# A change to a kernel

A Trainium2 kernel in Tile for eight cores. Each change is traced through the code before it is run; then its result is given, and at the end why.

## The inputs

From the reference program:

~~~python
kernel_name = 'mk_xattn_ffn_d2_seqx_r4_96589d'
~~~

The reference program's inputs, by name, type and shape, before any split over the cores:

~~~text
x: bfloat16 [4, 1024, 256]
ctx_1024: bfloat16 [4, 77, 256]
L0_xattn_Wq: bfloat16 [256, 256]
L0_xattn_bq: bfloat16 [256]
L0_xattn_Wk: bfloat16 [256, 256]
L0_xattn_bk: bfloat16 [256]
L0_xattn_Wv: bfloat16 [256, 256]
L0_xattn_bv: bfloat16 [256]
L0_xattn_Wo: bfloat16 [256, 256]
L0_xattn_bo: bfloat16 [256]
L0_ffn_gate: bfloat16 [256, 8]
L0_ffn_W1: bfloat16 [8, 256, 512]
L0_ffn_b1: bfloat16 [8, 512]
L0_ffn_W2: bfloat16 [8, 512, 256]
L0_ffn_b2: bfloat16 [8, 256]
L1_xattn_Wq: bfloat16 [256, 1024]
L1_xattn_Wk: bfloat16 [256, 1024]
L1_xattn_Wv: bfloat16 [256, 1024]
L1_xattn_Wo: bfloat16 [1024, 256]
L1_xattn_bo: bfloat16 [256]
L1_xattn_q_gamma: bfloat16 [64]
L1_xattn_q_beta: bfloat16 [64]
L1_xattn_k_gamma: bfloat16 [64]
L1_xattn_k_beta: bfloat16 [64]
L1_ffn_gate_w: bfloat16 [8, 256]
L1_ffn_w1: bfloat16 [8, 256, 1024]
L1_ffn_b1: bfloat16 [8, 1024]
L1_ffn_w2: bfloat16 [8, 1024, 256]
L1_ffn_b2: bfloat16 [8, 256]
~~~

## The kernel

This version passes the check below. Parts that the changes do not touch are left out, as marked.

~~~python
import concourse.bass as bass
import concourse.tile as tile
from concourse import mybir, replica_groups
from concourse.libnrt import PhysicalAddress
from contextlib import ExitStack
ACT = mybir.ActivationFunctionType
ALU = mybir.AluOpType
AX = mybir.AxisListType
F32 = mybir.dt.float32
BF = mybir.dt.bfloat16
GROUP = [list(range(8))]
def input_shard_spec():
# ... lines 13 to 16 left out
class Task:
    def __init__(self, gen, prio, after=(), lat=0.0):
        self.gen, self.prio, self.after, self.lat = gen, prio, list(after), lat
        self.ready, self.done = 0.0, None
def run_tasks(tasks):
    now = 0.0
    left = list(tasks)
    while left:
        best, soon = None, None
        for k in left:
            if any(a.done is None for a in k.after):
                continue
            r = max([k.ready] + [a.done + k.lat for a in k.after])
            if r <= now and (best is None or k.prio < best.prio):
                best = k
            if soon is None or r < soon:
                soon = r
        if best is None:
            now = soon
            continue
        try:
            pe, lat = next(best.gen)
            now += pe
            best.ready = now + lat
        except StopIteration:
            best.done = max(now, best.ready)
            left.remove(best)
def kernel(tc, ins, outs):
    nc = tc.nc
    out = outs[0]
    V, S, G, T = nc.vector, nc.scalar, nc.gpsimd, nc.tensor
    P = 128
    SC = 77
    with ExitStack() as es:
        cst = es.enter_context(tc.sbuf_pool(name="cst", bufs=1))
        wk = es.enter_context(tc.sbuf_pool(name="wk", bufs=2))
        xp = es.enter_context(tc.sbuf_pool(name="xp", bufs=4))
        hp = es.enter_context(tc.sbuf_pool(name="hp", bufs=3))
        p1 = es.enter_context(tc.psum_pool(name="p1", bufs=4))
# ... lines 56 to 62 left out
        ident = cst.tile([P, P], BF, name="ident")
        G.memset(ident[:], 0.0)
        G.affine_select(out=ident[:], in_=ident[:], compare_op=ALU.not_equal, fill=1.0, base=0,
                        pattern=[[-1, P]], channel_multiplier=1)
        xr = cst.tile([P, 4, 256], BF, name="xr", tag="xr")
# ... lines 68 to 77 left out
        wv0 = w0[:, 2]
# ... lines 79 to 87 left out
        bv0, bo0, bo1 = brow[:, 0, :], brow[:, 1, :], brow[:, 2, :]
# ... lines 89 to 91 left out
        for i, n in enumerate(["q_gamma", "q_beta", "k_gamma", "k_beta"]):
            nc.sync.dma_start(out=rows[96 + i:97 + i, :].rearrange("a (c d) -> a c d", c=2),
                              in_=ins["L1_xattn_" + n].rearrange("(a c d) -> a c d", a=1, c=1).broadcast_to((1, 2, 64)))
# ... lines 95 to 102 left out
        wo0 = w0[:, 3]
        nc.sync.dma_start(out=wo0, in_=ins["L0_xattn_Wo"].rearrange(kd, p=P))
# ... lines 105 to 110 left out
            nc.sync.dma_start(out=w10[:, e:e + 2], in_=ins["L0_ffn_W1"][e:e + 2].rearrange("e (k p) n -> p e k n", p=P))
            nc.sync.dma_start(out=w20[:, e:e + 2], in_=ins["L0_ffn_W2"][e:e + 2].rearrange("e (k p) n -> p e k n", p=P))
        load_ffn0(0)
        w11 = cst.tile([P, 8, 2, 1024], BF, name="w11")
# ... lines 115 to 120 stand in the diff
        V.memset(mk8[:], 1.0)
        G.affine_select(out=mk8[:], in_=mk8[:], compare_op=ALU.is_ge, fill=0.0, base=0,
                        pattern=[[-16, 8]], channel_multiplier=1)
        G.affine_select(out=mk8[:], in_=mk8[:], compare_op=ALU.is_ge, fill=0.0, base=15,
                        pattern=[[16, 8]], channel_multiplier=-1)
        def rstd(var_ap, np_, n, scale=1.0, name="rs"):
            v = wk.tile([P, 16], F32, name=name + "v", tag="rsv", bufs=3)
            r = wk.tile([P, 16], F32, name=name, tag="rs", bufs=3)
            V.tensor_scalar(out=v[0:np_, 0:n], in0=var_ap, scalar1=scale, scalar2=1e-5, op0=ALU.mult, op1=ALU.add)
            G.tensor_tensor(out=r[0:np_, 0:n], in0=v[0:np_, 0:n], in1=nhalf[0:np_, 0:n], op=ALU.pow)
            return r
        def ln_half(xh, xT, name, xn=None):
            mv = wk.tile([P, 2, 2], F32, name="mv", tag="mv")
            for i in range(2):
                st = wk.tile([P, 6], F32, name="st", tag="st")
                V.bn_stats(out=st[:], in_=xh[:, i, :])
# ... lines 137 to 143 stand in the diff
            yield 0.0, 3.0
            pt = p1.tile([P, 2, 256], BF, name="pt", tag="a")
            for k in range(2):
                for i in range(2):
                    T.transpose(pt[:, k, i * P:(i + 1) * P], xn[:, i, k * P:(k + 1) * P], ident[:])
            S.copy(out=xT[:], in_=pt[:])
            yield 0.25, 0.8
        def drain(g):
            for _ in g:
                pass
        wrm = wk.tile([P, 512], BF, name="wrm", tag="tT", bufs=2)
        V.memset(wrm[:], 0.0)
        def warm(n):
            pw = p2.tile([P, 512], F32, name="pw", tag="up")
            for _ in range(n):
                T.matmul(pw[:], lhsT=wrm[:, 0:P], rhs=wrm[:], start=True, stop=True)
        warm(5)
        blockA = ExitStack()
        stat = cst.tile([P, 2, 10], F32, name="stat")
        V.memset(stat[:], 1.0)
        peer = cst.tile([P, 2, 10], F32, name="peer")
        ccA = blockA.enter_context(tc.collective(replica_groups=GROUP, alternate_barrier_sems=True, shared_outs=[peer[:]], sems=1))
        xT0 = [wk.tile([P, 2, 256], BF, name=f"xT0{h}", tag="xT", bufs=4) for h in range(2)]
        lg = [ln_half(xr[:, 2 * h:2 * h + 2], xT0[h], "a0") for h in range(2)]
        next(lg[0])
        pc = p1.tile([P, 4], BF, name="pc", tag="a")
        T.transpose(pc[:], rowa[:], ident[0:4, 0:4])
        cols0 = cst.tile([P, 4], F32, name="cols0")
        pcx = p1.tile([P, 2, 80], BF, name="pcx", tag="a")
        for k in range(2):
            T.transpose(pcx[:, k, 0:SC], ctx[:, k * P:(k + 1) * P], ident[0:SC, 0:SC])
        cT = cst.tile([P, 2, SC], BF, name="cT")
        S.copy(out=cT[:], in_=pcx[:, :, 0:SC])
        S.copy(out=cols0[:], in_=pc[:])
        S.mul(out=cols0[:, 0:2], in_=cols0[:, 0:2], mul=0.25)
        next(lg[0])
        next(lg[1])
        cTr = cst.tile([P, 2, 17, SC], BF, name="cTr", tag="cTr")
# ... lines 182 to 193 left out
        M = cst.tile([P, 10, 16], F32, name="M")
        G.memset(M[:], 1.0)
        G.affine_select(out=M[:], in_=M[:], compare_op=ALU.is_ge, fill=0.0, base=0,
                        pattern=[[128, 10], [-77, 16]], channel_multiplier=1)
        G.affine_select(out=M[:], in_=M[:], compare_op=ALU.is_ge, fill=0.0, base=76,
                        pattern=[[-128, 10], [77, 16]], channel_multiplier=-1)
        qT = wk.tile([P, 2, 512], BF, name="qT0", tag="tT", bufs=2)
        for j in range(2):
# ... lines 202 to 206 left out
            S.activation(out=qT[:, j, :], in_=pq[:], func=ACT.Identity, bias=cols0[:, j:j + 1], scale=0.25)
        NR = [128, 128, 128, 128, 104]
        E0a = cst.tile([P, 2, 5, 512], BF, name="E0", tag="Z")
        E0 = [E0a[:, j] for j in range(2)]
        for j in range(2):
            for t in range(5):
                n = NR[t]
                c = j * 5 + t
                ps = p1.tile([P, 512], F32, name="ps", tag="a")
                T.matmul(ps[0:n, :], lhsT=kbd[:, j].rearrange("p h s -> p (h s)")[:, t * P:t * P + n],
                         rhs=qT[:, j, :], start=True, stop=True)
                V.tensor_reduce(out=stat[0:n, 0, c:c + 1], in_=ps[0:n, :], axis=AX.X, op=ALU.max, negate=True)
                S.activation(out=E0[j][0:n, t, :], in_=ps[0:n, :], func=ACT.Exp, bias=stat[0:n, 0, c:c + 1],
                             accum_out=stat[0:n, 1, c:c + 1])
        me_of = {}
        for c in range(128):
            pa = PhysicalAddress.from_phys(c)
            me_of[pa.to_logical()] = pa
        for arm in tc.SwitchCoreId([mybir.EngineType.Pool], n=128):
            pr = replica_groups.get_hbm_peer(arm.pa)
            ccA.remote_dma(peer[:], stat[:], remote_sem=ccA.sems[0], pid=pr.peer_pid, routing_id=pr.peer_routing_id,
                           dma_engine_mask=pr.peer_dma_mask)
            ccA.wait_inc(ccA.sems[0], pr.peer_dma_mask.bit_count(), acquire=[peer[:]], expected_ns=2500)
        blockA.close()
        with tc.manual_schedule(engines={mybir.EngineType.SP}):
            V.tensor_copy(out=w10[0:1, 2, 0, 0:1], in_=peer[0:1, 0, 0:1])
            load_ffn0(2)
            load_ffn0(4)
            load_ffn0(6)
            wq1 = loadw("wq1", ins["L1_xattn_Wq"].rearrange(kd, p=P), [P, 2, 1024])
            wo1 = loadw("wo1", ins["L1_xattn_Wo"].rearrange(kd, p=P), [P, 8, 256])
# ... lines 238 to 297 stand in the diff
        G.memset(sel2[64:128, 1:2], 1.0)
        HB = [(0, 6), (6, 12), (12, 16)]
        cols = cst.tile([P, 104], F32, name="cols")
        g1 = cst.tile([P, 2, 8], BF, name="g1")
        pc = p1.tile([P, 104], BF, name="pc1", tag="a")
        T.transpose(pc[:], rows[:], ident[0:104, 0:104])
        S.copy(out=cols[:], in_=pc[:])
        S.mul(out=cols[:, 98:100], in_=cols[:, 98:100], mul=0.125)
        pg = p1.tile([P, 2, P], BF, name="pg", tag="a")
        for k in range(2):
            T.transpose(pg[:, k, :], g1r[:, k * P:(k + 1) * P], ident[:])
        V.tensor_copy(out=g1[:], in_=pg[:, :, 0:8])
        def ctx_side():
            kn = wk.tile([P, 16, 64], BF, name="kn", tag="an")
            kc = hp.tile([SC, 16, 64], BF, name="kc", tag="h")
            ksq = hp.tile([SC, 16, 64], BF, name="ksq", tag="h")
            km = cst.tile([SC, 16], F32, name="km")
            pk1 = [p1.tile([SC, 512], F32, name="pk1", tag="a") for _ in range(2)]
# ... lines 316 to 318 left out
            for n in range(2):
# ... lines 320 to 322 left out
                V.tensor_scalar(out=m_, in0=m_, scalar1=1.0 / 64, scalar2=None, op0=ALU.mult)
                V.tensor_tensor(out=kc[:, n * 8:n * 8 + 8], in0=hv, in1=m_[:, :, None].broadcast_to((SC, 8, 64)), op=ALU.subtract)
            S.activation(out=ksq[:], in_=kc[:], func=ACT.Square)
            ks = cst.tile([SC, 16], F32, name="ks")
            V.reduce_sum(out=ks[:], in_=ksq[:], axis=AX.X)
            krs = rstd(ks[:], SC, 16, scale=1.0 / 64, name="krs")
            G.tensor_tensor(out=kn[0:SC], in0=kc[:], in1=krs[0:SC, :, None].broadcast_to((SC, 16, 64)), op=ALU.mult)
            for i in range(10):
                n, nh = NT1[i], hi[i] - lo[i] + 1
                pv = p1.tile([P, 3, 64], F32, name="pv1", tag="a")
                for k in range(2):
                    T.matmul(pv[0:n, 0:nh, :], lhsT=cTr[:, k].rearrange("p h s -> p (h s)")[:, i * P:i * P + n],
                             rhs=wv1[:, k, lo[i] * 64:(hi[i] + 1) * 64], start=k == 0, stop=k == 1)
                G.tensor_copy(out=vbd1[:, i, 0:nh, 64], in_=M[:, i, lo[i]:hi[i] + 1])
                vt = wk.tile([P, 3, 64], BF, name="vt", tag="vt")
                S.copy(out=vt[0:n, 0:nh], in_=pv[0:n, 0:nh, :])
                G.tensor_tensor(out=vbd1[0:n, i, 0:nh, 0:64], in0=vt[0:n, 0:nh],
                                in1=M[0:n, i, lo[i]:hi[i] + 1, None].broadcast_to((n, nh, 64)), op=ALU.mult)
                yield 0.2, 0.1
            pkt = p1.tile([P, 8, SC + 1], BF, name="pkt", tag="a")
            for c in range(8):
                T.transpose(pkt[:, c, 0:SC], kn[0:SC].rearrange("p h d -> p (h d)")[:, c * P:(c + 1) * P], ident[0:SC, 0:SC])
            for hh in range(2):
                r = slice(hh * 64, hh * 64 + 64)
                S.activation(out=kbd1[r, :, hh, :], in_=pkt[r, :, 0:SC], func=ACT.Identity,
                             bias=cols[r, 99:100], scale=cols[r, 98:99])
            yield 0.5, 1.0
            V.tensor_copy(out=brep[:], in_=cols[:, 97:98].broadcast_to((P, P)))
            for (h0, h1) in HB:
# ... lines 352 to 358 stand in the diff
                wv = wq1[:, k, :].rearrange("p (h d) -> p h d", h=16)
                V.reduce_sum(out=wm[:], in_=wv, axis=AX.X)
                V.tensor_scalar(out=wm[:], in0=wm[:], scalar1=1.0 / 64, scalar2=None, op0=ALU.mult)
                G.tensor_tensor(out=wv, in0=wv, in1=wm[:, :, None].broadcast_to((P, 16, 64)), op=ALU.subtract)
                yield 0.0, 1.5
        gb = [cst.tile([P, 2, P], BF, name=f"gb{h}") for h in range(2)]
        for h in range(2):
            G.memset(gb[h][:], 0.0)
        def softmax_gate(xT, g):
            pl = p1.tile([P, 2, 8], F32, name="pl", tag="a")
# ... lines 369 to 375 left out
            V.tensor_tensor(out=pr_[:], in0=pl[:], in1=m8[:, :, 0:1].broadcast_to((P, 2, 8)), op=ALU.subtract)
            S.activation(out=pr_[:], in_=pr_[:], func=ACT.Exp)
            return pl, m8, pr_
        def gates0(xT, h, Gt):
            pl, m8, pr_ = softmax_gate(xT, g0)
            mk = wk.tile([P, 2, 8], F32, name="mk0", tag="mk0")
            V.tensor_tensor(out=mk[:], in0=pl[:], in1=m8[:, :, 1:2].broadcast_to((P, 2, 8)), op=ALU.is_ge)
            sm = wk.tile([P, 2], F32, name="sm", tag="sm")
            V.reduce_sum(out=sm[:], in_=pr_[:], axis=AX.X)
            V.reciprocal(out=sm[:], in_=sm[:])
            V.tensor_tensor(out=pr_[:], in0=pr_[:], in1=sm[:, :, None].broadcast_to((P, 2, 8)), op=ALU.mult)
            V.tensor_tensor(out=Gt[:], in0=mk[:], in1=pr_[:], op=ALU.mult)
            V.reduce_sum(out=sm[:], in_=Gt[:], axis=AX.X)
            V.tensor_scalar(out=sm[:], in0=sm[:], scalar1=1e-12, scalar2=None, op0=ALU.max)
            V.reciprocal(out=sm[:], in_=sm[:])
            V.tensor_tensor(out=Gt[:], in0=Gt[:], in1=sm[:, :, None].broadcast_to((P, 2, 8)), op=ALU.mult)
            V.tensor_copy(out=gb[h][:, :, 0:8], in_=Gt[:])
        gTs = [cst.tile([P, 2, P], BF, name=f"gT{h}") for h in range(2)]
        def expert_cols(h):
            pgt = p1.tile([P, 2, P], BF, name="pgt", tag="a")
            for i in range(2):
# ... lines 397 to 402 stand in the diff
            expert_cols(h)
            yield 0.15, 0.5
            pb = p1.tile([P, 2, 256], F32, name="pb", tag="a")
            for i in range(2):
                T.matmul(pb[:, i, :], lhsT=gTs[h][:, i, :], rhs=b2p[:, 0, :], start=True, stop=True)
            V.tensor_tensor(out=x2[h][:], in0=pb[:], in1=x1[h][:], op=ALU.add)
            yield 0.25, 0.3
        def ffn(xTs, h_, w1, w2, cb, nh, Gt, accs):
            xT, acc = xTs[h_], accs[h_]
            prev = None
            py = None
            for e in range(9):
                ht = hp.tile([P, nh, 256], BF, name="h", tag="h") if e < 8 else None
                for i2 in range(4 if e == 8 else max(4, nh // 2)):
                    if e < 8 and i2 < nh // 2:
# ... lines 418 to 422 left out
                        for u in range(2):
                            i = i2 * 2 + u
                            S.activation(out=ht[:, i, :], in_=ph[:, u, :], func=ACT.Relu, bias=cols[:, cb + e * nh + i:cb + e * nh + i + 1])
                        yield 0.46, 0.0
                    if prev is not None:
                        pe_, ph_ = prev
                        i, part = i2 // 2, i2 % 2
                        if i2 == 0:
                            py = p2.tile([P, 2, 256], F32, name="py", tag="dn" if e % 2 else "ac", bufs=1)
                        for k in range(part * nh // 2, (part + 1) * nh // 2):
                            T.matmul(py[:, i, :], lhsT=ph_[:, k, i * P:(i + 1) * P], rhs=w2[:, pe_, k, :], start=k == 0, stop=k == nh - 1)
                        if part == 1:
                            V.scalar_tensor_tensor(out=acc[:, i, :], in0=py[:, i, :], scalar=Gt[:, i, pe_:pe_ + 1], in1=acc[:, i, :],
                                                   op0=ALU.mult, op1=ALU.add)
                        yield 0.11 * nh / 2, 0.0
                prev = (e, ht)
        qTh, qrs = {}, {}
        def attn1_q(h):
            yield from ln_half(x2[h], xT2[h], "a1")
            qT1 = wk.tile([P, 8, 256], BF, name="qT1", tag="qT1", bufs=1)
            pss = p1.tile([P, 2, 16], F32, name="pss", tag="a")
            for c2 in range(4):
                pq = p1.tile([P, 2, 256], F32, name="pq1", tag="a")
                for u in range(2):
# ... lines 447 to 453 stand in the diff
                for u in range(2):
                    c = c2 * 2 + u
                    for i in range(2):
# ... lines 457 to 480 stand in the diff
                yield 0.3, 0.1
            yield 0.0, 2.2 * lat
            ET = wk.tile([P, 10, P], BF, name="ET", tag="ET")
            Ef = E[:].rearrange("p h s -> p (h s)")
            for (a, b) in ((0, 5), (5, 10)):
                pet = p1.tile([P, 5, P], BF, name="pet", tag="a")
                nlast = NT1[b - 1]
                for c in range(a, b):
                    T.transpose(pet[0:NT1[c], c - a, :], Ef[:, c * P:c * P + NT1[c]], ident[:])
                if a == 0:
                    V.tensor_copy(out=ET[:, a:b, :], in_=pet[:])
                else:
                    S.copy(out=ET[:, a:b - 1, :], in_=pet[:, 0:b - a - 1, :])
                    S.copy(out=ET[0:nlast, b - 1, :], in_=pet[0:nlast, b - a - 1, :])
                yield 0.3, 0.1
            yield 0.0, 1.0 * lat
# ... lines 497 to 501 left out
            for h in range(16):
                if h == HB[bi][0]:
                    pav = p1.tile([P, 6, 65], F32, name="pav", tag="a")
# ... lines 505 to 509 left out
                if h == HB[bi][1] - 1:
                    nh = h - b0 + 1
# ... lines 512 to 515 left out
                    yield 0.45, 0.1
            yield 0.0, 1.0 * lat
            pat = p1.tile([P, 8, P], BF, name="pat", tag="a")
            for c in range(8):
                T.transpose(pat[:, c, :], an[:].rearrange("p h d -> p (h d)")[:, c * P:(c + 1) * P], ident[:])
            aT = wk.tile([P, 8, P], BF, name="aT", tag="tT", bufs=2)
            S.copy(out=aT[:], in_=pat[:])
            yield 0.5, 1.3 * lat
            po = p1.tile([P, 256], F32, name="po1", tag="a")
            for k in range(8):
                T.matmul(po[:], lhsT=aT[:, k, :], rhs=wo1[:, k, :], start=k == 0, stop=False)
            T.matmul(po[:], lhsT=ones[:], rhs=bo1, start=False, stop=True)
            V.tensor_tensor(out=x3[h_][:, i, :], in0=po[:], in1=xh[:, i, :], op=ALU.add)
            yield 1.0, 0.4
# ... lines 530 to 535 left out
        def half_T(n):
            return Lazy(lambda h: wk.tile([P, 2, 256], BF, name=f"{n}{h}", tag="xT", bufs=4))
        def half_x(n):
            return Lazy(lambda h: xp.tile([P, 2, 256], F32, name=f"{n}{h}", tag="xs"))
        xT1, xT2, xT3 = half_T("xT1"), half_T("xT2"), half_T("xT3")
        x2, x3 = half_x("x2"), half_x("x3")
        G0 = [cst.tile([P, 2, 8], F32, name=f"G0{h}") for h in range(2)]
        P0 = [Task(prelude0(h), 1 + 0.1 * h) for h in range(2)]
        C = Task(ctx_side(), 3, P0)
# ... lines 545 to 551 stand in the diff
            A1.append([t0, t1])
        NB = 9
# ... lines 554 to 566 stand in the diff
        wtok = cst.tile([P, 4], F32, name="wtok")
        kp = cst.tile([P, 4], F32, name="kp")
        tri = cst.tile([P, P], BF, name="tri")
        onef = cst.tile([P, P], F16, name="onef")
        lt = cst.tile([P, 8], F32, name="lt")
        zz = cst.tile([P, P], BF, name="zz")
# ... lines 573 to 579 stand in the diff
            G.iota(pcol[:], pattern=[[P, NB]], base=0, channel_multiplier=1, allow_small_or_imprecise_dtypes=True)
            G.tensor_copy(out=idf[:], in_=ident[:])
            G.memset(onef[:], 1.0)
            G.memset(zz[:], 0.0)
            for h in range(2):
                G.memset(gb[h][:], 0.0)
            G.affine_select(out=tri[:], in_=ones[:], compare_op=ALU.is_ge, fill=0.0, base=-1,
                            pattern=[[1, P]], channel_multiplier=-1)
            ltm = cst.tile([P, 15], F32, name="ltm")
            G.memset(ltm[:], 0.0)
            G.memset(ltm[:, 0:7], 1.0)
# ... lines 591 to 596 stand in the diff
            rt = cst.tile([P, 2 * 2 * W + NB * 256], BF, name="rt", tag="A")
            late["PG"] = [rt[:, h * 2 * W:(h + 1) * 2 * W].rearrange("p (t s) -> p t s", t=2) for h in range(2)]
            late["y"] = rt[:, 4 * W:].rearrange("p (b d) -> p b d", b=NB)
            late["xs"] = cst.tile([P, 2, 2, W], BF, name="xs", tag="Z")
            late["cev"], late["allf"] = cev, a
            late["cc"] = es.enter_context(tc.collective(replica_groups=GROUP, alternate_barrier_sems=True,
# ... lines 603 to 609 stand in the diff
                for k in range(2):
                    T.matmul(pl[:, i, :], lhsT=xT3[h][:, k, i * P:(i + 1) * P], rhs=g1[:, k, :], start=k == 0, stop=k == 1)
            m8 = wk.tile([P, 2, 8], F32, name="m8", tag="m8")
            ix = wk.tile([P, 2, 8], mybir.dt.uint32, name="ix", tag="ix")
# ... lines 614 to 616 left out
            ixf = wk.tile([P, 2], F32, name="ixf", tag="ixf")
            V.tensor_copy(out=ixf[:], in_=ix[:, :, 0])
            V.tensor_tensor(out=mk1_[:, r], in0=i8[:, None, :].broadcast_to((P, 2, 8)),
                            in1=ixf[:, :, None].broadcast_to((P, 2, 8)), op=ALU.is_equal)
# ... lines 621 to 626 stand in the diff
            V.tensor_copy(out=rk[:, 2 * h], in_=pcn[:, 0])
            V.tensor_tensor(out=rk[:, 2 * h + 1], in0=pcn[:, 0], in1=mk1_[:, 2 * h], op=ALU.add)
            rk2 = rk[:, r]
            ge = wk.tile([P, 2, 8], F32, name="ge", tag="ge")
            V.tensor_scalar(out=ge[:], in0=rk2, scalar1=128.0, scalar2=None, op0=ALU.is_ge)
            V.tensor_tensor(out=ge[:], in0=ge[:], in1=c8[:, None, 1, :].broadcast_to((P, 2, 8)), op=ALU.mult)
            V.tensor_tensor(out=ge[:], in0=ge[:], in1=c8[:, None, 0, :].broadcast_to((P, 2, 8)), op=ALU.add)
            V.tensor_tensor(out=ge[:], in0=ge[:], in1=rk2, op=ALU.add)
            V.tensor_tensor(out=ge[:], in0=ge[:], in1=mk1_[:, r], op=ALU.mult)
            pos = wk.tile([P, 2], F32, name="pos", tag="pos")
# ... lines 637 to 643 stand in the diff
            ov = wk.tile([P, 8], F32, name="ov", tag="ov")
            V.scalar_tensor_tensor(out=ov[:], in0=cn[:, h, 1], scalar=128.0, in1=i8[:], op0=ALU.is_gt, op1=ALU.mult)
            ei = wk.tile([P, 1], I32, name="ei", tag="ei")
            V.reduce_max(out=ei[:], in_=ov[:], axis=AX.X)
            late["posh", h], late["ei", h] = posh, ei
            late["pl", h] = (pl, m8)
            pr_ = wk.tile([P, 2, 8], F32, name="prb", tag="prb")
            V.tensor_tensor(out=pr_[:], in0=pl[:], in1=m8[:, :, 0:1].broadcast_to((P, 2, 8)), op=ALU.subtract)
            late["pr", h] = pr_
            yield 0.1, 3.5
        def load_over(h):
            ev = nc.values_load(late["ei", h][0:1, 0:1], engines=[mybir.EngineType.SP, mybir.EngineType.Pool], min_val=0, max_val=7)
# ... lines 656 to 659 left out
            G.tensor_copy(out=bo[:, h, :], in_=cols[:, 32:96].rearrange("p (e i) -> p e i", e=8)[:, bass.ds(ev, 1), :].rearrange("p e i -> p (e i)"))
            late["s", h] = (s1, s2)
        def side1(h):
            pr_ = late["pr", h]
            S.activation(out=pr_[:], in_=pr_[:], func=ACT.Exp)
            w_ = wtok[:, 2 * h:2 * h + 2]
            V.reduce_sum(out=w_, in_=pr_[:], axis=AX.X)
            V.reciprocal(out=w_, in_=w_)
            V.tensor_copy(out=gb[h][:, :, 0:8], in_=mk1_[:, 2 * h:2 * h + 2])
            expert_cols(h)
# ... lines 670 to 676 stand in the diff
            for q in range(3):
                c = slice(q * 384, q * 384 + 384)
# ... lines 679 to 685 stand in the diff
                        V.tensor_copy(out=xs[:, k, c], in_=pg_[:])
                yield 0.8, 0.3 if q else 0.0
            acc = p2.tile([P, 2, 256], F32, name="acc", tag="ac", bufs=1)
# ... lines 689 to 697 stand in the diff
            def down(blk, ht):
                w2 = w21[:, blk] if blk < 8 else late["s", h][1]
                py = p2.tile([P, 256], F32, name="pyb", tag="dn", bufs=1)
                for k in range(8):
# ... lines 702 to 704 left out
            for blk in [0, 1, 2, 3, 4, 5, 8, 6, 7]:
                w1 = w11[:, blk] if blk < 8 else late["s", h][0]
                ht = hp.tile([P, 8, P], BF, name="hs", tag="h")
                for q in range(2):
                    ph = p2.tile([P, 4, P], F32, name="phs", tag="up")
                    for u in range(4):
                        i = q * 4 + u
                        for k in range(2):
                            T.matmul(ph[:, u, :], lhsT=w1[:, k, i * P:(i + 1) * P], rhs=xs[:, k, blk * P:(blk + 1) * P], start=k == 0, stop=k == 1)
                    for u in range(4):
                        i = q * 4 + u
                        bcol = cols[:, 32 + blk * 8 + i:33 + blk * 8 + i] if blk < 8 else bo[:, h, i:i + 1]
                        if u % 2 == 0:
                            S.activation(out=ht[:, i, :], in_=ph[:, u, :], func=ACT.Relu, bias=bcol)
                        else:
                            V.tensor_scalar(out=ht[:, i, :], in0=ph[:, u, :], scalar1=bcol, scalar2=0.0, op0=ALU.add, op1=ALU.max)
                    yield 0.55, 0.0
                if prev is not None:
                    down(*prev)
                    yield 1.05, 0.0
                if prev2 is not None:
                    back(prev2, False)
                    yield 0.27, 0.0
# ... lines 728 to 740 left out
        def count():
# ... lines 742 to 744 left out
            inc = cc.remote_dma_broadcast_einops(cev[0:1], cnt[0:1], remote_sem=cc.sems[0], repeat="R p f -> S p R f")
# ... lines 746 to 755 left out
            V.tensor_tensor(out=kk[:], in0=rk[:], in1=offs[:, None, :].broadcast_to((P, 4, 8)), op=ALU.add)
            V.tensor_scalar(out=kk[:], in0=kk[:], scalar1=640.0, scalar2=None, op0=ALU.is_lt)
            V.tensor_tensor(out=kk[:], in0=kk[:], in1=mk1_[:], op=ALU.mult)
            V.reduce_sum(out=kp[:], in_=kk[:], axis=AX.X)
            V.tensor_tensor(out=wtok[:, 2:4], in0=wtok[:, 2:4], in1=kp[:, 2:4], op=ALU.mult)
            yield 0.0, 0.1
        def send(t):
            a, cc = late["allf"], late["cc"]
            h, i = t // 2, t % 2
            src, sc_ = (late["x4"], kp[:, t:t + 1]) if h == 0 else (late["acc"], wtok[:, t:t + 1])
            V.scalar_tensor_tensor(out=a[:, 0, t, :], in0=src[:, i, :], scalar=sc_, in1=x3[h][:, i, :], op0=ALU.mult, op1=ALU.add)
            for arm in tc.SwitchCoreId([mybir.EngineType.Pool, mybir.EngineType.SP], n=128):
                me = arm.logical % 8
                base = arm.logical - me
                root = me_of[base]
                if me:
                    m = replica_groups.get_dma_mask_from_physical(arm.pa.phys, root.phys)
                    cc.remote_dma(a[:, me, t, :], a[:, 0, t, :], remote_sem=cc.sems[1 + t],
                                  pid=root.pnc, routing_id=root.rid, dma_engine_mask=m)
                else:
                    tot = sum(replica_groups.get_dma_mask_from_physical(me_of[base + r].phys, arm.pa.phys).bit_count() for r in range(1, 8))
# ... lines 777 to 779 left out
            yield 0.0, 0.0
        def overload(h):
            load_over(h)
# ... lines 783 to 800 stand in the diff
        with blk("b3"):
            load_over(1)
            for _ in range(15):
                next(fb)
        drain(cg)
        drain(send(0))
        drain(send(1))
        with blk("b4"):
            drain(fb)
        drain(send(2))
        drain(send(3))
~~~

## The check

Each version is built for the chip and then run in the instruction-level simulator with its race detector on. The run must end, and the outputs must be finite and agree with the reference within bounds. A version can fail by a data race, a semaphore race, a deadlock, NaN or inf, wrong values, a read of memory that it has not written, or a refusal by the build. The simulator fills memory that was never written with NaN and refuses most reads of bytes that still belong to an earlier tile. Tile gives a tile its slot at its first write; tiles of one tag take their slots in the order in which the code first writes them, while other ready work may be reordered; a deadlock over slots is found when the kernel is built.

## Change 1, to the kernel above

~~~diff
--- before.py
+++ after.py
@@ -115,6 +115,8 @@
         w21 = cst.tile([P, 8, 8, 256], BF, name="w21")
         nhalf = cst.tile([P, 16], F32, name="nhalf")
         V.memset(nhalf[:], -0.5)
+        phalf = cst.tile([P, 16], F32, name="phalf")
+        V.memset(phalf[:], 0.5)
         ones = cst.tile([P, P], BF, name="ones")
         V.memset(ones[:], 1.0)
         mk8 = cst.tile([P, 8], BF, name="mk8")
@@ -137,7 +139,7 @@
                 V.bn_aggr(out=mv[:, i, :], in_=st[:])
             rs = rstd(mv[:, :, 1], P, 2)
             if xn is None:
-                xn = wk.tile([P, 2, 256], BF, name="xn", tag="xn")
+                xn = wk.tile([P, 2, 256], BF, name="xn", tag="xn", bufs=1)
             for i in range(2):
                 V.tensor_scalar(out=xn[:, i, :], in0=xh[:, i, :], scalar1=mv[:, i, 0:1],
                                 scalar2=rs[:, i:i + 1], op0=ALU.subtract, op1=ALU.mult)
@@ -238,60 +240,22 @@
             for e in range(8):
                 nc.sync.dma_start(out=w11[:, e], in_=ins["L1_ffn_w1"][e].rearrange("(k p) n -> p k n", p=P))
                 nc.sync.dma_start(out=w21[:, e], in_=ins["L1_ffn_w2"][e].rearrange("(k p) n -> p k n", p=P))
-        warm(8)
-        vbd = cst.tile([P, 2, 5, P], BF, name="vbd", tag="vbd")
-        G.memset(vbd[:, :, 4, :], 0.0)
-        for t in range(5):
-            n = NR[t]
-            pv = p1.tile([P, 256], F32, name="pv", tag="a")
-            for k in range(2):
-                T.matmul(pv[0:n, :], lhsT=cTr[:, k].rearrange("p h s -> p (h s)")[:, t * P:t * P + n],
-                         rhs=wv0[:, k, :], start=k == 0, stop=False)
-            T.matmul(pv[0:n, :], lhsT=ones[:, 0:n], rhs=bv0, start=False, stop=True)
-            V.tensor_tensor(out=vbd[0:n, :, t, :].rearrange("p j (h d) -> p j h d", h=8),
-                            in0=pv[0:n, :].rearrange("p (j h d) -> p j h d", j=2, h=8),
-                            in1=M[0:n, t, None, 0:8, None].broadcast_to((n, 2, 8, 16)), op=ALU.mult)
-        gm = cst.tile([P, 10], F32, name="gm")
-        V.tensor_tensor(out=gm[:], in0=stat[:, 0], in1=peer[:, 0], op=ALU.min)
-        dd = cst.tile([P, 2, 10], F32, name="dd")
-        V.tensor_tensor(out=dd[:, 0], in0=gm[:], in1=stat[:, 0], op=ALU.subtract)
-        V.tensor_tensor(out=dd[:, 1], in0=gm[:], in1=peer[:, 0], op=ALU.subtract)
-        S.activation(out=dd[:], in_=dd[:], func=ACT.Exp)
-        den = cst.tile([P, 2, 10], F32, name="den")
-        V.tensor_tensor(out=den[:, 0], in0=dd[:, 0], in1=stat[:, 1], op=ALU.mult)
-        V.tensor_tensor(out=den[:, 1], in0=dd[:, 1], in1=peer[:, 1], op=ALU.mult)
-        V.tensor_tensor(out=den[:, 0], in0=den[:, 0], in1=den[:, 1], op=ALU.add)
-        V.reciprocal(out=den[:, 0], in_=den[:, 0])
-        V.tensor_tensor(out=dd[:, 0], in0=dd[:, 0], in1=den[:, 0], op=ALU.mult)
-        for j in range(2):
-            V.tensor_tensor(out=vbd[:, j], in0=vbd[:, j], in1=dd[:, 0, j * 5:j * 5 + 5, None].broadcast_to((P, 5, P)), op=ALU.mult)
-        aT0 = wk.tile([P, 2, 512], BF, name="aT0", tag="tT", bufs=2)
-        for j in range(2):
-            pa_ = p1.tile([P, 512], F32, name="pa", tag="a")
-            for t in range(5):
-                n = NR[t]
-                T.matmul(pa_[:], lhsT=vbd[0:n, j, t, :], rhs=E0[j][0:n, t, :], start=t == 0, stop=t == 4)
-            if j == 0:
-                S.copy(out=aT0[:, j, :], in_=pa_[:])
-            else:
-                V.tensor_copy(out=aT0[:, j, :], in_=pa_[:])
-        x1 = [xp.tile([P, 2, 256], F32, name=f"x1{h}", tag="xs") for h in range(2)]
-        for h in range(2):
-            po = p1.tile([P, 2, 256], F32, name="po", tag="a")
-            for i in range(2):
-                t = h * 2 + i
-                for k in range(2):
-                    T.matmul(po[:, i, :], lhsT=aT0[:, k, t * P:(t + 1) * P], rhs=wo0[:, k, :], start=k == 0, stop=False)
-                T.matmul(po[:, i, :], lhsT=ones[:], rhs=bo0, start=False, stop=True)
-            V.tensor_tensor(out=x1[h][:], in0=po[:], in1=xr[:, 2 * h:2 * h + 2], op=ALU.add)
+        late0 = {}
         kbd1 = cst.tile([P, 8, 2, SC], BF, name="kbd1", tag="kbd")
         G.memset(kbd1[:], 0.0)
         NT1 = [128] * 9 + [80]
         lo = [(i * P) // SC for i in range(10)]
         hi = [min(15, (i * P + 127) // SC) for i in range(10)]
         vbd1 = cst.tile([P, 10, 3, 65], BF, name="vbd1", tag="vbd")
-        bk = cst.tile([P, 16, SC], F32, name="bk", tag="W0")
+        bk = cst.tile([P, 16, SC], BF, name="bk")
         brep = cst.tile([P, P], BF, name="brep")
+        eye16 = cst.tile([P, 16], F32, name="eye16")
+        G.memset(eye16[:], 0.0)
+        G.affine_select(out=eye16[:], in_=eye16[:], compare_op=ALU.not_equal, fill=1.0, base=0,
+                        pattern=[[-1, 16]], channel_multiplier=1)
+        sdp = [cst.tile([P, P], BF, name=f"sdp{i}") for i in range(2)]
+        for i in range(2):
+            G.memset(sdp[i][:], 0.0)
         sel2 = cst.tile([P, 2], BF, name="sel2")
         G.memset(sel2[:], 0.0)
         G.memset(sel2[0:64, 0:1], 1.0)
@@ -352,7 +316,7 @@
                 pb_ = p1.tile([P, 6, SC], F32, name="pbk", tag="a")
                 for c in range(h0 // 2, h1 // 2):
                     T.matmul(pb_[:, c * 2 - h0:c * 2 - h0 + 2, :], lhsT=brep[:], rhs=kbd1[:, c], start=True, stop=True)
-                S.copy(out=bk[:, h0:h1], in_=pb_[:, 0:h1 - h0, :])
+                V.tensor_tensor(out=bk[:, h0:h1], in0=pb_[:, 0:h1 - h0, :], in1=eye16[:, h0:h1, None].broadcast_to((P, h1 - h0, SC)), op=ALU.mult)
             yield 0.6, 0.0
             for k in range(2):
                 wm = wk.tile([P, 16], F32, name="wm", tag="wm")
@@ -397,6 +361,7 @@
                 T.transpose(pgt[:, i, :], gb[h][:, i, :], ident[:])
             S.copy(out=gTs[h][:], in_=pgt[:])
         def prelude0(h):
+            x1 = late0["x1"]
             yield from ln_half(x1[h], xT1[h], "f")
             gates0(xT1[h], h, G0[h])
             yield 0.2, 2.5
@@ -447,7 +412,7 @@
                     c = c2 * 2 + u
                     for k in range(2):
                         T.matmul(pq[:, u, :], lhsT=wq1[:, k, c * P:(c + 1) * P], rhs=xT2[h][:, k, :], start=k == 0, stop=k == 1)
-                sq = wk.tile([P, 2, 256], BF, name="sq", tag="sq", bufs=3)
+                sq = wk.tile([P, 2, 256], BF, name="sq", tag="sq", bufs=2)
                 S.activation(out=sq[:], in_=pq[:], func=ACT.Square)
                 S.activation(out=qT1[:, c2 * 2:c2 * 2 + 2, :], in_=pq[:], func=ACT.Copy, scale=cols[:, 96:97])
                 yield 0.5, 0.0
@@ -457,24 +422,33 @@
                         T.matmul(pss[:, i, c * 2:c * 2 + 2], lhsT=sq[:, u, i * P:(i + 1) * P], rhs=sel2[:], start=True, stop=True)
                 yield 0.2, 0.0
             v = wk.tile([P, 2, 16], F32, name="qvar", tag="qvar")
-            r = wk.tile([P, 2, 16], F32, name="qrs", tag="qrs")
             V.tensor_scalar(out=v[:], in0=pss[:], scalar1=1.0 / 64, scalar2=1e-5, op0=ALU.mult, op1=ALU.add)
-            for i in range(2):
-                G.tensor_tensor(out=r[:, i], in0=v[:, i], in1=nhalf[:], op=ALU.pow)
-            qTh[h], qrs[h] = qT1, r
-            yield 0.0, 3.0
+            qTh[h], qrs[h] = qT1, v
+            yield 0.0, 0.3
         def attn1(h_, i, lat):
-            xh, qTt, rs = x2[h_], qTh[h_], qrs[h_]
+            xh, qTt = x2[h_], qTh[h_]
+            sd = wk.tile([P, 16], F32, name="sd", tag="sd")
+            rs = wk.tile([P, 16], F32, name="rsq", tag="rsq")
+            G.tensor_tensor(out=sd[:], in0=qrs[h_][:, i], in1=phalf[:], op=ALU.pow)
+            V.tensor_copy(out=sdp[i][:, 0:16], in_=sd[:])
+            V.reciprocal(out=rs[:], in_=sd[:])
+            yield 0.0, 3.3
+            psd = p1.tile([P, P], BF, name="psd", tag="a")
+            T.transpose(psd[:], sdp[i][:], ident[:])
+            sdT = wk.tile([P, P], BF, name="sdT", tag="sdT")
+            S.copy(out=sdT[:], in_=psd[:])
+            yield 0.1, 0.4
             E = wk.tile([P, 16, SC], BF, name="E", tag="E")
             mx = wk.tile([P, 16], F32, name="mxh", tag="mxh")
             for (h0, h1) in HB:
                 nh = h1 - h0
                 psc = p1.tile([P, 6, SC], F32, name="psc", tag="a")
                 for c in range(h0 // 2, h1 // 2):
-                    T.matmul(psc[:, c * 2 - h0:c * 2 - h0 + 2, :], lhsT=qTt[:, c, i * P:(i + 1) * P], rhs=kbd1[:, c], start=True, stop=True)
+                    o = psc[:, c * 2 - h0:c * 2 - h0 + 2, :]
+                    T.matmul(o, lhsT=qTt[:, c, i * P:(i + 1) * P], rhs=kbd1[:, c], start=True, stop=False)
+                    T.matmul(o, lhsT=sdT[:], rhs=bk[:, c * 2:c * 2 + 2], start=False, stop=True)
                 sc = wk.tile([P, 6, SC], F32, name="sc", tag="sc", bufs=3)
-                V.tensor_tensor(out=sc[:, 0:nh], in0=psc[:, 0:nh, :], in1=rs[:, i, h0:h1, None].broadcast_to((P, nh, SC)), op=ALU.mult)
-                G.tensor_tensor(out=sc[:, 0:nh], in0=sc[:, 0:nh], in1=bk[:, h0:h1], op=ALU.add)
+                V.tensor_tensor(out=sc[:, 0:nh], in0=psc[:, 0:nh, :], in1=rs[:, h0:h1, None].broadcast_to((P, nh, SC)), op=ALU.mult)
                 V.reduce_max(out=mx[:, h0:h1], in_=sc[:, 0:nh], axis=AX.X)
                 V.tensor_tensor(out=sc[:, 0:nh], in0=sc[:, 0:nh], in1=mx[:, h0:h1, None].broadcast_to((P, nh, SC)), op=ALU.subtract)
                 S.activation(out=E[:, h0:h1, :], in_=sc[:, 0:nh], func=ACT.Exp)
@@ -545,7 +519,7 @@
         F0 = [Task(ffn(xT1, h, w10, w20, 0, 4, G0[h], x2), 10 + h, [P0[h]]) for h in range(2)]
         A1, AQ = [], []
         for h in range(2):
-            tq = Task(attn1_q(h), 2 + 0.1 * h, [F0[h], C] + ([AQ[0]] if h else []), lat=0.5)
+            tq = Task(attn1_q(h), 2 + 0.1 * h, [F0[h], C] + (A1[0] if h else []), lat=0.5)
             t0 = Task(attn1(h, 0, 1.2), 2.03 + 0.1 * h, [tq])
             t1 = Task(attn1(h, 1, 1.2), 2.05 + 0.1 * h, [tq], lat=1.5)
             AQ.append(tq)
@@ -554,13 +528,11 @@
         W = NB * P
         F16 = mybir.dt.float16
         I32 = mybir.dt.int32
-        ixp = cst.tile([P, W + 512], F16, name="ixp", tag="cTr")
-        iota = ixp[:, 0:W]
         idf = cst.tile([P, P], F16, name="idf")
         i8 = cst.tile([P, 8], F32, name="i8")
         c8 = cst.tile([P, 2, 8], F32, name="c8")
         pcol = cst.tile([P, NB], F32, name="pcol")
-        xn3 = cst.tile([P, 4, 256], BF, name="xn3", tag="xr")
+        xn3 = [cst.tile([P, 2, 256], BF, name="xn30"), None]
         mk1_ = cst.tile([P, 4, 8], F32, name="mk1_")
         rk = cst.tile([P, 4, 8], F32, name="rk")
         cn = cst.tile([P, 2, 2, 8], F32, name="cn")
@@ -573,7 +545,6 @@
         bo = cst.tile([P, 2, 8], F32, name="bo")
         late = {}
         def consts1():
-            G.iota(iota, pattern=[[1, W]], base=0, channel_multiplier=0, allow_small_or_imprecise_dtypes=True)
             G.iota(i8[:], pattern=[[1, 8]], base=0, channel_multiplier=0, allow_small_or_imprecise_dtypes=True)
             G.iota(c8[:, 0, :], pattern=[[P, 8]], base=0, channel_multiplier=0, allow_small_or_imprecise_dtypes=True)
             G.iota(c8[:, 1, :], pattern=[[-P, 8]], base=896, channel_multiplier=0, allow_small_or_imprecise_dtypes=True)
@@ -591,6 +562,9 @@
             G.tensor_copy(out=lt[:], in_=ltm[:, bass.ds(7 - pid, 8)])
             yield 0.0, 0.0
         def open_late():
+            ixp = cst.tile([P, W + 512], F16, name="ixp", tag="cTr")
+            late["ixp"] = ixp
+            G.iota(ixp[:, 0:W], pattern=[[1, W]], base=0, channel_multiplier=0, allow_small_or_imprecise_dtypes=True)
             cev = cst.tile([P, 8, 8], F16, name="cev")
             G.memset(cev[:], 0.0)
             a = cst.tile([P, 8, 4, 256], BF, name="allf", tag="B")
@@ -603,7 +577,9 @@
                                                         shared_outs=[cev[:], a[:]], sems=5))
             yield 0.0, 0.0
         def prelude1(h):
-            yield from ln_half(x3[h], xT3[h], "f", xn3[:, 2 * h:2 * h + 2])
+            if h:
+                xn3[1] = cst.tile([P, 2, 256], BF, name="xn31", tag="xr")
+            yield from ln_half(x3[h], xT3[h], "f", xn3[h])
             r = slice(2 * h, 2 * h + 2)
             pl = p1.tile([P, 2, 8], F32, name="pl", tag="a")
             for i in range(2):
@@ -621,6 +597,7 @@
             cb = wk.tile([P, 8], BF, name="cb", tag="cb")
             V.tensor_tensor(out=cb[:], in0=mk1_[:, 2 * h], in1=mk1_[:, 2 * h + 1], op=ALU.add)
             yield 0.2, 1.3
+            yield 'cut', 0.0
             pcn = p1.tile([P, 2, 8], F32, name="pcn", tag="a")
             T.matmul(pcn[:, 0], lhsT=tri[:], rhs=cb[:], start=True, stop=True)
             T.matmul(pcn[:, 1], lhsT=ones[:], rhs=cb[:], start=True, stop=True)
@@ -637,7 +614,7 @@
             V.reduce_sum(out=pos[:], in_=ge[:], axis=AX.X)
             PG = late["PG"][h]
             for i in range(2):
-                V.tensor_scalar(out=PG[:, i, :], in0=iota, scalar1=pos[:, i:i + 1], scalar2=None, op0=ALU.is_equal)
+                V.tensor_scalar(out=PG[:, i, :], in0=late["ixp"][:, 0:W], scalar1=pos[:, i:i + 1], scalar2=None, op0=ALU.is_equal)
             posh = wk.tile([P, 2], F16, name="posh", tag="posh")
             V.tensor_copy(out=posh[:], in_=pos[:])
             V.tensor_copy(out=cn[:, h, 1], in_=pcn[:, 1])
@@ -670,7 +647,7 @@
             ppos = p1.tile([P, 256], F32, name="ppos", tag="a")
             for i in range(2):
                 T.matmul(ppos[:, i * P:(i + 1) * P], lhsT=late["posh", h][:, i:i + 1].broadcast_to((P, P)), rhs=idf[:], start=True, stop=True)
-            S.copy(out=ixp[:, W + h * 256:W + (h + 1) * 256], in_=ppos[:])
+            S.copy(out=late["ixp"][:, W + h * 256:W + (h + 1) * 256], in_=ppos[:])
             yield 0.4, 0.5
         def sparse_ffn(h):
             PG, y, xs = late["PG"][h], late["y"], late["xs"][:, h]
@@ -679,7 +656,7 @@
                 for k in range(2):
                     pg_ = p1.tile([P, 384], F32, name="pgx", tag="a")
                     for i in range(2):
-                        T.matmul(pg_[:], lhsT=xn3[:, 2 * h + i, k * P:(k + 1) * P], rhs=PG[:, i, c], start=i == 0, stop=i == 1)
+                        T.matmul(pg_[:], lhsT=xn3[h][:, i, k * P:(k + 1) * P], rhs=PG[:, i, c], start=i == 0, stop=i == 1)
                     if k == 0:
                         S.copy(out=xs[:, k, c], in_=pg_[:])
                     else:
@@ -689,9 +666,9 @@
             T.matmul(acc[:].rearrange("p a b -> p (a b)"), lhsT=zz[:], rhs=b2p[:].rearrange("p a b -> p (a b)"), start=True, stop=False)
             for i in range(2):
                 T.matmul(acc[:, i, :], lhsT=gTs[h][:, i, :], rhs=b2p[:, 1, :], start=False, stop=False)
-            posB = ixp[:, W + h * 256:W + (h + 1) * 256]
+            posB = late["ixp"][:, W + h * 256:W + (h + 1) * 256]
             def back(blk, last):
-                PT = wk.tile([P, 256], BF, name="PT", tag="PT", bufs=3)
+                PT = wk.tile([P, 256], BF, name="PT", tag="PT", bufs=2)
                 V.tensor_scalar(out=PT[:], in0=posB, scalar1=pcol[:, blk:blk + 1], scalar2=None, op0=ALU.is_equal)
                 for i in range(2):
                     T.matmul(acc[:, i, :], lhsT=PT[:, i * P:(i + 1) * P], rhs=y[:, blk, :], start=False, stop=last and i == 1)
@@ -783,18 +760,71 @@
             yield 0.0, 0.0
         def blk(name):
             return tc.block(name=name, schedule_with_timeline_sim=True)
-        K1 = Task(consts1(), 4, [C])
-        P1 = [Task(prelude1(h), 1 + 0.1 * h, [*A1[h], K1], lat=0.4) for h in range(2)]
-        LO = Task(overload(0), 1.4, [P1[0], C])
-        SI = [Task(side1(h), 6, [P1[h]]) for h in range(2)]
-        FF = Task(sparse_ffn(0), 12, [P1[0], SI[0], LO])
-        run_tasks(P0)
+        def front(g):
+            for v in g:
+                if v[0] == "cut":
+                    return
+                yield v
+        pre1 = [prelude1(h) for h in range(2)]
+        P1f = Task(front(pre1[0]), 1, A1[0], lat=0.4)
+        drain(consts1())
         with blk("b1"):
-            run_tasks([C, *F0, AQ[0], *A1[0]])
-        run_tasks([K1])
+            warm(8)
+            vbd = cst.tile([P, 2, 5, P], BF, name="vbd", tag="vbd")
+            G.memset(vbd[:, :, 4, :], 0.0)
+            for t in range(5):
+                n = NR[t]
+                pv = p1.tile([P, 256], F32, name="pv", tag="a")
+                for k in range(2):
+                    T.matmul(pv[0:n, :], lhsT=cTr[:, k].rearrange("p h s -> p (h s)")[:, t * P:t * P + n],
+                             rhs=wv0[:, k, :], start=k == 0, stop=False)
+                T.matmul(pv[0:n, :], lhsT=ones[:, 0:n], rhs=bv0, start=False, stop=True)
+                V.tensor_tensor(out=vbd[0:n, :, t, :].rearrange("p j (h d) -> p j h d", h=8),
+                                in0=pv[0:n, :].rearrange("p (j h d) -> p j h d", j=2, h=8),
+                                in1=M[0:n, t, None, 0:8, None].broadcast_to((n, 2, 8, 16)), op=ALU.mult)
+            gm = cst.tile([P, 10], F32, name="gm")
+            V.tensor_tensor(out=gm[:], in0=stat[:, 0], in1=peer[:, 0], op=ALU.min)
+            dd = cst.tile([P, 2, 10], F32, name="dd")
+            V.tensor_tensor(out=dd[:, 0], in0=gm[:], in1=stat[:, 0], op=ALU.subtract)
+            V.tensor_tensor(out=dd[:, 1], in0=gm[:], in1=peer[:, 0], op=ALU.subtract)
+            S.activation(out=dd[:], in_=dd[:], func=ACT.Exp)
+            den = cst.tile([P, 2, 10], F32, name="den")
+            V.tensor_tensor(out=den[:, 0], in0=dd[:, 0], in1=stat[:, 1], op=ALU.mult)
+            V.tensor_tensor(out=den[:, 1], in0=dd[:, 1], in1=peer[:, 1], op=ALU.mult)
+            V.tensor_tensor(out=den[:, 0], in0=den[:, 0], in1=den[:, 1], op=ALU.add)
+            V.reciprocal(out=den[:, 0], in_=den[:, 0])
+            V.tensor_tensor(out=dd[:, 0], in0=dd[:, 0], in1=den[:, 0], op=ALU.mult)
+            for j in range(2):
+                V.tensor_tensor(out=vbd[:, j], in0=vbd[:, j], in1=dd[:, 0, j * 5:j * 5 + 5, None].broadcast_to((P, 5, P)), op=ALU.mult)
+            aT0 = wk.tile([P, 2, 512], BF, name="aT0", tag="tT", bufs=2)
+            for j in range(2):
+                pa_ = p1.tile([P, 512], F32, name="pa", tag="a")
+                for t in range(5):
+                    n = NR[t]
+                    T.matmul(pa_[:], lhsT=vbd[0:n, j, t, :], rhs=E0[j][0:n, t, :], start=t == 0, stop=t == 4)
+                if j == 0:
+                    S.copy(out=aT0[:, j, :], in_=pa_[:])
+                else:
+                    V.tensor_copy(out=aT0[:, j, :], in_=pa_[:])
+            x1 = [xp.tile([P, 2, 256], F32, name=f"x1{h}", tag="xs") for h in range(2)]
+            late0["x1"] = x1
+            for h in range(2):
+                po = p1.tile([P, 2, 256], F32, name="po", tag="a")
+                for i in range(2):
+                    t = h * 2 + i
+                    for k in range(2):
+                        T.matmul(po[:, i, :], lhsT=aT0[:, k, t * P:(t + 1) * P], rhs=wo0[:, k, :], start=k == 0, stop=False)
+                    T.matmul(po[:, i, :], lhsT=ones[:], rhs=bo0, start=False, stop=True)
+                V.tensor_tensor(out=x1[h][:], in0=po[:], in1=xr[:, 2 * h:2 * h + 2], op=ALU.add)
+            run_tasks([*P0, C, *F0, AQ[0], *A1[0], AQ[1], P1f])
         drain(open_late())
+        P1r = Task(pre1[0], 1)
+        P1 = Task((v for v in pre1[1] if v[0] != "cut"), 1.1, A1[1], lat=0.4)
+        LO = Task(overload(0), 1.4, [P1r])
+        SI = [Task(side1(0), 6, [P1r]), Task(side1(1), 6, [P1])]
+        FF = Task(sparse_ffn(0), 12, [P1r, SI[0], LO])
         with blk("b2"):
-            run_tasks([AQ[1], *A1[1], *P1, LO, *SI, FF])
+            run_tasks([P1r, *A1[1], P1, LO, *SI, FF])
         cg = count()
         next(cg)
         fb = sparse_ffn(1)
~~~

### Trace

1. Hunks in order.
   - `phalf`: new F32 [P,16] constant of 0.5.
   - `xn`: two slots become one.
   - Layer-0 value/output code is moved into block b1, and `late0` carries `x1`. `bk` leaves tag W0 and becomes BF. `eye16` and `sdp[0..1]` are new.
   - `bk` copy becomes a product with `eye16`.
   - `prelude0` fetches `x1` from `late0`.
   - `sq` goes from 3 slots to 2. `qrs` now stores the variance. `attn1` builds `sd`, `rs` and `sdT` and adds the bias by a second matmul; one PSUM tile `psd` is added in tag "a".
   - `AQ[1]` waits for `A1[0]`.
   - `ixp` (tag cTr) moves to `open_late`. `xn3` is split into `xn30` (own slot) and `xn31` (tag xr). `prelude1` gains a cut. `PT` goes from 3 slots to 2.
   - The tail is regrouped: `consts1` first, then b1, `open_late`, b2.

2. Is the new bias algebra right? Old score: `psc*rs + bk`, rs = v^-0.5. New: `sd` = v^0.5 by pow with `phalf`, and `rs` = 1/sd. The second matmul adds the sum over p of sdT[p,token]·bk[p,h,s].
   - `eye16` starts at zero; `affine_select` with `not_equal` and expression p−j fills 1 only where p=j. So `bk` row p is nonzero only for head p, and rows 16..127 are zero.
   - The sum is sd[token,h]·bias[h,s]. Multiplying by `rs[:, h0:h1, None]` gives psc·rs + bias. Rounding `sd` and `bk` to bf16 disturbs the bias alone, by well under one percent. The algebra holds.

3. Could zero times garbage make NaN? `sdp[i]` is memset over all 128 columns, and columns 0:16 are rewritten by `V.tensor_copy`. The transpose therefore covers finite data, and `S.copy(out=sdT[:], in_=psd[:])` fills all of `sdT`. `bk` is written for heads 0..5, 6..11 and 12..15 on all 128 partitions. Each `pb_` group is filled by the matmuls with c = 0..2, 3..5 and 6..7. No hole is found.

4. Accumulation in the bank: for c=0, start=True covers columns 0..153, then start=False adds onto the same columns; c=1 then starts in the same bank. The Trainium skill's PSUM page says a first matmul clears the whole bank's bits on the quadrants it writes, which destroys a group still open there. Here group c=0 already took its second matmul before c=1 starts, and matmuls complete in program order. With six heads the tile is 6·77·4 = 1848 bytes, inside one bank. The clearing reaches finished groups only.

5. Operand legality. `bk` product: PSUM in0 plus SBUF in1 on VectorE, one PSUM input. `psd` is BF with a BF input, unit step, 128 columns, so whole words. GpSimd pow takes `qrs` and `phalf`, both SBUF F32. Both operands of the new matmul are BF, shapes [128,128] and [128,2,77]. All are legal.

6. Moved layer-0 block: who could take its buffers between the old place and b1?
   - `w0` (`wv0`, `wo0`): the old `bk` shared W0, but the new one has its own slot.
   - `cTr`: `ixp` is now created and first written in `open_late`, after b1.
   - `xr`: `xn31` is created in `prelude1(1)`, in b2. `xn30` has its own slot.
   - `E0` (Z): `xs` is allocated in `open_late`.
   - `vbd1` was requested earlier but the printed writes are in `ctx_side`, inside b1 after `vbd`'s `G.memset`. The slot comes at first write, so `vbd` is first. Lines 316 to 318 are not shown.
   - `kbd1` memset follows the last `kbd` read, in the layer-0 scores.
   - `wrm` in tT: `warm(8)` still reads it; `aT0` is third in that tag and can take the slot of `qT0`, whose score reads come earlier.

7. `x1 = late0["x1"]` sits in a generator body. It runs at the first `next`, inside `run_tasks` in b1, after `late0["x1"] = x1`. The name resolves.

8. Does one `xn` slot lock? In b1 `P0[0]` writes xn and yields 3.0; `P0[1]` then writes its xn before `P0[0]`'s transposes appear in the code. The second write must wait for those transposes. They need xn of half 0, `ident` and a tag-"a" `pt`, whose turn precedes half 1's. None of these depends on the blocked write, and ready work may pass it. `mv` has two slots and `rs` three. Later, `attn1_q(0)` and `attn1_q(1)` use xn one after the other, and `prelude1` brings its own. No cycle.

9. `qT1` has one slot. `AQ[1]` depends on `A1[0]`, a list already appended when h=1 is built, so all reads of the first `qT1` precede the second write in the code. `qvar`, `sd`, `rsq` and `sdT` have two slots for at most two live tiles each.

10. Tag "h", three slots: by the task clock `P0[0]` is done near 7.95 and `F0[0]` emits one step before `P0[1]` ends near 8.4. Order is ht0, kc, ksq: three tiles. ht1 waits for `kc` or `ksq`, whose readers do not need ht1. It drains.

11. The cut: `front` returns at `'cut'`, but `pre1[0]` still holds the generator, so it stays open and `P1r` resumes it. Every yield is a pair with a first element, and the task for half 1 filters the cut out. The resumed part reads `late["PG"]` and `late["ixp"]`, both set by `open_late` before b2. `pl` stays live across the cut in one of four "a" slots; `AQ[1]` needs `pss` plus a rotating `pq`, so three suffice.

12. `xT` order: xT3[0] and xT2[1] take the fifth to seventh places with xT2[0]. They need xT0 and xT1[0], whose readers are done or come earlier through `F0[0]`. `xs`: x3[0] takes x1's slot after `prelude0`'s add.

13. `consts1` earlier: it writes i8, c8, tri, `lt` and clears `gb`, and `gates0` fills `gb` columns 0:8 afterwards. Nothing it overwrites holds live data. Dependencies in `run_tasks` are all present: K1 is gone from every list, and C is done before b2.

14. Space: growth is about 2464 (bk) + 512 (sdp) + 512 (sdT) + 1024 (xn30) + 384 small, minus 1024 (xn), 1024 (sq), 512 (PT) and 256 (qrs). That is roughly 2 KiB, less if W0 shrinks. The total cannot be formed; the reduced slot counts offset much of it.

15. Weighing: no definite fault is met. The riskiest new access is the layer-0 reads of `cTr`, `xr` and `w0` after other allocations; it is closed by `ixp` and `xn31` being created later and `bk` losing tag W0. Remaining doubt is slot pressure with single `xn` and the unseen space total. The forecast is a pass.

Verdict before the run: it passes the check (chance of passing: 79 in 100).

### Result

The version passed the check.

## Why change 1 passed

A near version deadlocked:

~~~text
concourse.bass_interp.DeadlockException: Deadlock detected!
Tile xn3_647 (needed by I-1730, InstTensorScalarPtr from kernel.py::144) is waiting for a slot of tag 'xr' of pool 'cst' (bufs=1); all of that tag's slots are held by xr_124.
If the tiles on a line above must be live at the same time, raise bufs= for their tag or give some of them another tag.
Core 0, ins I-1748, InstMatmult from kernel.py::150 deadlocked waiting for instruction I-1730, InstTensorScalarPtr from kernel.py::144 to complete in instruction I-1748
Core 0, ins I-1749, InstMatmult from kernel.py::150 deadlocked waiting for instruction I-1731, InstTensorScalarPtr from kernel.py::144 to complete in instruction I-1749
[cut]
~~~

From that version to this one:

~~~diff
--- before.py
+++ after.py
@@ -140,5 +140,5 @@
             rs = rstd(mv[:, :, 1], P, 2)
             if xn is None:
-                xn = wk.tile([P, 2, 256], BF, name="xn", tag="xn")
+                xn = wk.tile([P, 2, 256], BF, name="xn", tag="xn", bufs=1)
             for i in range(2):
                 V.tensor_scalar(out=xn[:, i, :], in0=xh[:, i, :], scalar1=mv[:, i, 0:1],
@@ -533,5 +533,5 @@
         c8 = cst.tile([P, 2, 8], F32, name="c8")
         pcol = cst.tile([P, NB], F32, name="pcol")
-        xn3 = cst.tile([P, 4, 256], BF, name="xn3", tag="xr")
+        xn3 = [cst.tile([P, 2, 256], BF, name="xn30"), None]
         mk1_ = cst.tile([P, 4, 8], F32, name="mk1_")
         rk = cst.tile([P, 4, 8], F32, name="rk")
@@ -578,5 +578,7 @@
             yield 0.0, 0.0
         def prelude1(h):
-            yield from ln_half(x3[h], xT3[h], "f", xn3[:, 2 * h:2 * h + 2])
+            if h:
+                xn3[1] = cst.tile([P, 2, 256], BF, name="xn31", tag="xr")
+            yield from ln_half(x3[h], xT3[h], "f", xn3[h])
             r = slice(2 * h, 2 * h + 2)
             pl = p1.tile([P, 2, 8], F32, name="pl", tag="a")
@@ -655,5 +657,5 @@
                     pg_ = p1.tile([P, 384], F32, name="pgx", tag="a")
                     for i in range(2):
-                        T.matmul(pg_[:], lhsT=xn3[:, 2 * h + i, k * P:(k + 1) * P], rhs=PG[:, i, c], start=i == 0, stop=i == 1)
+                        T.matmul(pg_[:], lhsT=xn3[h][:, i, k * P:(k + 1) * P], rhs=PG[:, i, c], start=i == 0, stop=i == 1)
                     if k == 0:
                         S.copy(out=xs[:, k, c], in_=pg_[:])
~~~

Tag `xr` has one slot, held from the start by the input tile `xr`. Change 1 moves `in1=xr[:, 2 * h:2 * h + 2]` into block b1. It also puts the first LayerNorm of `prelude1(0)` into b1, through `P1f`.

The near version allocated all of `xn3` with `tag="xr"`, so the V.tensor_scalar in `P1f` needed that slot inside the block that still reads `xr`. The message names this pair: `xn3_647` waits while the slot is held by `xr_124`. It does not say why `xr` is never freed, although its read comes earlier in b1. Likely a tile written before a block and read in it is released only after the block.

Here `xn3 = [cst.tile([P, 2, 256], BF, name="xn30"), None]` gives half 0 its own slot. `xn31` keeps tag `xr`, but `prelude1(1)` first writes it in b2, after b1. The sparse matmul reads `xn3[h]` accordingly. In the earlier passing kernel `xr` was last read before b1 and `xn3` first written in b2.

The deciding rule, from the message: a first write waits until its tag's slot is free.

On a chip. No chip run of this version is shown, and a pass in the simulator leaves that open.

The trace in hindsight. Step 6 decided it: "`xn31` is created in `prelude1(1)`, in b2. `xn30` has its own slot." Its question was about buffers taken before b1, and it never saw that a first write of another tile of tag `xr` inside b1 deadlocks, so the facts close the risk but the reason was missed. Sharing a one-slot tag inside b1 is not itself the fault: `vbd` and `vbd1` do so, both first written in b1, and the version passed. Step 6 left lines 316 to 318 open, and step 14 formed no space total; the pass settles both for the build and simulator. The slot doubts of steps 8 to 12 are settled too.

To carry over. When code moves into a scheduled block, look for one-slot tags where a tile written before the block is read in it and another tile of the tag is first written in the same block; give the newcomer its own slot or write it first after the block.
